# A change to a kernel

A Trainium2 kernel in raw Bass. Each change is traced through the code before it is run; then its result is given, and at the end why.

## The inputs

From the reference program:

~~~python
kernel_name = 'mk_flamingo_gated_d4_seqx_r4_7b1bfe'
~~~

The reference program's inputs, by name, type and shape:

~~~text
x: float32 [4, 512, 256]
ctx_1024: float32 [4, 512, 256]
mask_BxS2_if1: int32 [4, 512]
mask_BxS2_bk0: bool [4, 512]
g_xattn: float32 [4]
g_ffn: float32 [4]
L0_xattn_Wq: float32 [256, 256]
L0_xattn_bq: float32 [256]
L0_xattn_Wk: float32 [256, 256]
L0_xattn_bk: float32 [256]
L0_xattn_Wv: float32 [256, 256]
L0_xattn_bv: float32 [256]
L0_xattn_Wo: float32 [256, 256]
L0_xattn_bo: float32 [256]
L0_ffn_gate_w: float32 [64, 256]
L0_ffn_w_gate: float32 [64, 192, 256]
L0_ffn_w_up: float32 [64, 192, 256]
L0_ffn_w_down: float32 [64, 256, 192]
L1_xattn_igate_w: float32 [4, 768]
L1_xattn_igate_b: float32 [4]
L1_xattn_fgate_w: float32 [4, 768]
L1_xattn_fgate_b: float32 [4]
L1_xattn_out_w: float32 [256]
L1_ffn_w_router: float32 [256]
L1_ffn_W1: float32 [256, 1024]
L1_ffn_b1: float32 [1024]
L1_ffn_W2: float32 [1024, 256]
L1_ffn_b2: float32 [256]
L2_xattn_ln_g: float32 [256]
L2_xattn_ln_b: float32 [256]
L2_xattn_cln_g: float32 [256]
L2_xattn_cln_b: float32 [256]
L2_xattn_Wq: float32 [256, 1024]
L2_xattn_Wkv: float32 [256, 128]
L2_xattn_Wo: float32 [1024, 256]
L2_xattn_Wff1: float32 [256, 2048]
L2_xattn_Wff2: float32 [1024, 256]
L2_ffn_Wp1: float32 [256, 128]
L2_ffn_bp1: float32 [128]
L2_ffn_Wp2: float32 [128, 8]
L2_ffn_bp2: float32 [8]
L2_ffn_W1: float32 [8, 256, 512]
L2_ffn_b1: float32 [8, 512]
L2_ffn_W2: float32 [8, 512, 256]
L2_ffn_b2: float32 [8, 256]
L2_ffn_Wo: float32 [256, 256]
L2_ffn_bo: float32 [256]
L3_xattn_g1: float32 [256]
L3_xattn_b1: float32 [256]
L3_xattn_g2: float32 [256]
L3_xattn_b2: float32 [256]
L3_xattn_Wq: float32 [256, 1024]
L3_xattn_Wkv: float32 [256, 2048]
L3_xattn_Wout: float32 [1024, 256]
L3_ffn_weight: float32 [256, 256]
L3_ffn_bias: float32 [256]
~~~

## The kernel

This version passes the check below. Parts that the changes do not touch are left out, as marked.

~~~python
from contextlib import ExitStack, contextmanager
import concourse.bass as bass
import numpy as np
from concourse import mybir
F32 = mybir.dt.float32
BF16 = mybir.dt.bfloat16
I32 = mybir.dt.int32
U32 = mybir.dt.uint32
ALU = mybir.AluOpType
ACT = mybir.ActivationFunctionType
AX = mybir.AxisListType
P = 128
B, S, D = 4, 512, 256
NT = S // P
DC = D // P
TOK = B * S
# ... lines 17 to 21 left out
E, TOPK, CAP, INTER = 64, 8, 64, 192
PAIRS = E // 2
IH = INTER // 2
SLOTS = E * CAP
# ... lines 26 to 47 left out
        self.eng, self.sem, self.n = eng, sem, 0
# ... lines 49 to 52 left out
def layernorm_steps(nc, link, src, dst, stats, tiles=NT, twice=False):
    s6, mv, rstd, var, half = (x[:, 0:tiles] for x in stats)
    for t in range(tiles):
        last = nc.vector.bn_stats(s6[:, t, :], src[:, t, :])
        if t == tiles // 2 - 1:
# ... lines 58 to 60 left out
    for t in range(tiles):
        last = nc.vector.bn_aggr(mv[:, t, :], s6[:, t, :])
    link(last)
    def rsqrt():
        link(nc.vector.tensor_scalar(rstd.bitcast(I32), var.bitcast(I32), -0.5, RSQRT_BITS, mult, add))
        for _ in range(RSQRT_STEPS):
            link(nc.vector.tensor_tensor(half, var, rstd, mult))
            link(nc.vector.scalar_tensor_tensor(out=half, in0=half, scalar=-0.5, in1=rstd, op0=mult, op1=mult))
            link(nc.vector.scalar_tensor_tensor(out=rstd, in0=half, scalar=1.5, in1=rstd, op0=add, op1=mult))
# ... lines 70 to 72 left out
    if twice:
        first = mv[:, :, 1]
        link(nc.vector.tensor_tensor(half, mv[:, :, 1], rstd, mult))
        link(nc.vector.tensor_tensor(var, half, rstd, mult))
# ... lines 77 to 81 left out
    if tiles > NT:
# ... lines 83 to 85 left out
    for t in range(tiles):
        last = nc.vector.tensor_scalar(dst[:, t, :], src[:, t, :], mv[:, t, 0:1], rstd[:, t:t + 1],
                                       subtract, mult)
        if t == tiles // 2 - 1:
# ... lines 90 to 95 left out
def quantise(nc, link, src, tiles, amax, scale):
# ... lines 97 to 101 left out
    for t in range(tiles):
        last = nc.vector.tensor_scalar(src[:, t, :], src[:, t, :], amax[:, t:t + 1], ROUND, mult, add)
        if t == tiles // 2 - 1:
# ... lines 105 to 137 left out
        before, need, count = {}, [0], 0
# ... lines 139 to 147 left out
        before, need, _ = plan(background)
# ... lines 149 to 198 left out
        before, _, _ = plan(background)
# ... lines 200 to 267 left out
def attention_pairs(nc, sem, name, ps, ident, groups, banks, q_of, k_of, v_of, mask, bufs, out, jobs, slots,
# ... lines 269 to 296 left out
    def turned_at(p, half, j):
        n = p * U + half * HALF + (j if banks == 1 else 0)
        return n, (0 if banks == 1 else j)
    def turned_to(p, half, j):
        n, kb = turned_at(p, half, j)
# ... lines 302 to 306 left out
        before, need, need_values, count = {}, [0], [0], 0
# ... lines 308 to 321 left out
    def tensor(pe, background={}):
        before, need, need_values, _ = plan(background)
# ... lines 324 to 344 left out
        def turn(p, half):
            for j in range(2):
                n, kb = turned_at(p, half, j)
                if j == 0 or banks == 1:
                    pe.wait_ge(probs_ready[half], n // U * HALF + n % HALF + 1)
                if half:
# ... lines 351 to 372 left out
        for p in range(N):
# ... lines 374 to 378 left out
            for half, jobs_here in enumerate(halves(p, before)):
                turn(p, half)
# ... lines 381 to 383 left out
    def vector(v, background={}):
        before = plan(background)[0]
        done = [0]
        def keep_jobs(group):
            for job in group:
# ... lines 389 to 403 left out
        def invert(p, half):
            n = p * U + half * HALF
# ... lines 406 to 408 left out
        def divide(p, half):
            v.wait_ge(recip_ready, 2 * p + half + 1)
            for n in range(p * U + half * HALF, p * U + (half + 1) * HALF):
                x = probs[n % np_]
                nc.vector.tensor_scalar(x, x, recip[:, n % 8:n % 8 + 1], None, mult).then_inc(probs_ready[half], 1)
# ... lines 414 to 446 left out
    def scalar(act):
# ... lines 448 to 453 left out
        def keep_turned(p, half):
# ... lines 455 to 457 left out
            for j in range(2):
                act.wait_ge(turned, 4 * p + 2 * half + j + 1)
                nc.scalar.activation(turned_to(p, half, j), turned_from(j), ACT.Copy).then_inc(kept[half], 1)
# ... lines 461 to 483 left out
            last = nc.tensor.transpose(ps[:, 7, t * P:(t + 1) * P], src[:, t, c * P:(c + 1) * P], ident)
        return last
    return product, keep_it
def on_vector(gen, slots, ready):
    def one(v):
        next(gen)
    def rest(v):
        for last in gen:
            pass
        last.then_inc(ready, 1)
    return [(None, one)] * (slots - 1) + [(None, rest)]
def run_jobs(jobs, ready, kept):
    def tensor(pe):
        for n, job in enumerate(j for j in jobs if j[0] is not None):
            if n:
                pe.wait_ge(kept, n)
            job[0](pe).then_inc(ready, 1)
    def vector(v):
        n = 0
        for product, copy in jobs:
            if product is None:
                copy(v)
            else:
                n += 1
                v.wait_ge(ready, n)
                copy(v).then_inc(kept, 1)
    return tensor, vector
def spread(steps, jobs):
    assert len(steps) == len(jobs)
    at = {}
    for n, job in zip(steps, jobs):
        at.setdefault(n, []).append(job)
    return at
def program(nc, a, out):
    ctx = ExitStack()
    with ctx:
        every = []
        def sem(name, scope=ctx):
            s = scope.enter_context(nc.semaphore(name))
            every.append(s)
            return s
        def keep(name, shape, dt=F32):
            return ctx.enter_context(nc.sbuf_tensor(name, shape, dt))
        @contextmanager
        def zeroed(since):
            yield
            nums = sorted(s.num for s in every[since:])
            starts = [n for n in nums if n - 1 not in nums]
            ends = [n + 1 for n in nums if n + 1 not in nums]
            for start, end in zip(starts, ends):
                nc.sync.sem_clear(range(start, end))
            nc.all_engine_barrier()
        x_d = nc.dram_tensor("x_scratch", [B, P, NT, D], F32, kind="Internal").ap()
        rows_d = nc.dram_tensor("normed_rows", [TOK + P, D], F32, kind="Internal").ap()
        taken_d = nc.dram_tensor("slot_token", [SLOTS, 3], U32, kind="Internal").ap()
        y_d = nc.dram_tensor("expert_rows", [TOK * TOPK, D], F32, kind="Internal").ap()
        ps = ctx.enter_context(nc.psum_tensor("ps", [P, 8, BANK], F32))
        consts = keep("consts", [P, 4, P])
        gates = keep("gates", [P, 8])
        vec = keep("vec", [P, 5, D])
        wq3 = keep("wq3f", [P, DC, D], BF16)
        scale3 = keep("scale3f", [P, D])
        taken = keep("taken", [P, PAIRS, 3], U32)
        place8 = keep("place8", [P, 2, NT, TOPK], U32)
        info8 = keep("info8", [P, 2, NT, TOPK, 3], U32)
        zero_rows = keep("zero_rows", [P, D])
        ident, upper, ones = consts[:, 0, :], consts[:, 1, :], consts[:, 2, :]
        keyrow = consts[:, 3, 0:E]
        bo0, outw1, b21, bo2, bias3 = (vec[:, i, :] for i in range(5))
        xb = keep("xb", [P, NT, D])
        xn = keep("xn", [P, NT, D])
        xnT = keep("xnT", [P, DC, S])
        ctxT = keep("ctxT", [P, DC, S])
        s6 = keep("s6", [P, 16, 6])
        mv = keep("mv", [P, 16, 2])
        stats = (s6, mv, keep("rstd", [P, 16]), keep("var", [P, 16]), keep("half", [P, 16]))
        least = keep("least", [P, 8])
        sums = keep("sums", [P, 8])
        recip = keep("recip", [P, 8])
        tmp = keep("tmp", [P, 2, D])
        consts_in, gates_in, vec_in = sem("consts_in"), sem("gates_in"), sem("vec_in")
        scattered = sem("scattered")
        gates_ready = sem("gates_ready")
# ... lines 567 to 575 stand in the diff
        with nc.sbuf_tensor("early", [P, EARLY * PAIR_WORDS], F32) as early:
            early_in = [sem(f"early_in_{i}") for i in range(EARLY)]
            layer0(nc, a, sem, every, zeroed, locals())
            experts(nc, a, sem, locals())
        layer1(nc, a, sem, every, zeroed, locals())
        layers2to3(nc, a, sem, every, zeroed, locals(), out)
def pair_weights(store, i):
    at = i * PAIR_WORDS
    up = store[:, at:at + UP_WORDS].rearrange("p (c e f) -> p c e f", c=DC, e=2)
    down = store[0:IH, at + UP_WORDS:at + PAIR_WORDS].rearrange("p (j e d) -> p j e d", j=2, e=2)
    return up, down
def load_pair(sp, a, place, pair, came):
    up, down = place
    sp.dma_start(up, a["L0_wgu"][pair]).then_inc(came, 16)
    sp.dma_start(down, a["L0_wd"][pair]).then_inc(came, 16)
def layer0(nc, a, allocate, every, zeroed, G):
    ps, ident, upper, ones, keyrow = G["ps"], G["ident"], G["upper"], G["ones"], G["keyrow"]
    gates, bo0, stats, early, early_in, zero_rows = (G[k] for k in ("gates", "bo0", "stats", "early", "early_in", "zero_rows"))
    xn, xnT, x1n, x1nT = G["xn"], G["xnT"], G["xb"], G["ctxT"]
    x_d, rows_d, y_d, taken_d = (G[k] for k in ("x_d", "rows_d", "y_d", "taken_d"))
    consts, vec, no_token = (G[k] for k in ("consts", "vec", "no_token"))
    consts_in, gates_in, vec_in, gates_ready, fill_ready, fill_out = (
        G[k] for k in ("consts_in", "gates_in", "vec_in", "gates_ready", "fill_ready", "fill_out"))
    place8, info8, scattered, scatter = G["place8"], G["info8"], G["scattered"], G["scatter"]
    LAG = 7
    WIDE, RING = 3, 12
    XS = 3
    BLOCKS = B * H0 * NT
# ... lines 604 to 609 stand in the diff
        def sem(name):
            return allocate(name, ctx)
        raw = keep("raw0", [P, NT * TOPK * E])
        junk = raw[:, :].rearrange("p (t k e) -> p t k e", t=NT, k=TOPK)
        wv_raw = raw[:, 0:DC * H0 * HPAD].rearrange("p (c h d) -> p c h d", c=DC, h=H0)
        wq, wk = keep("wq0", [P, DC, D]), keep("wk0", [P, DC, D])
        wv = keep("wv0", [P, DC, H0, DK0])
        wo = keep("wo0", [P, DC, D])
        wgate = keep("wgate0", [P, DC, E])
        bqk = keep("bqk0", [P, 2, DC])
        k_raw, q_raw = keep("k0_raw", [P, DC, S]), keep("q0_raw", [P, DC, S])
        ones_row = keep("ones0_row", [1, S])
        zero_row = keep("zero0_row", [1, S])
        bv = keep("bv0", [P, H0, HPAD])
        gbo = keep("gbo0", [P, D])
        xr = [keep(f"x0_{i}", [P, NT, D]) for i in range(XS)]
        xbs = [xr[b % XS] for b in range(B)]
        maskr = [keep(f"mask0_{i}", [P, S], I32) for i in range(2)]
        masks = [maskr[b % 2] for b in range(B)]
        mask_f = keep("mask0_f", [P, S])
        mask_add = keep("mask0_add", [P, S])
        taken_words = [0]
        def shared(words):
            taken_words[0] += words
            assert taken_words[0] <= EARLY * PAIR_WORDS
            return early[:, taken_words[0] - words:taken_words[0]]
        qs = [shared(QUADS * S).rearrange("p (g s) -> p g s", g=QUADS) for _ in range(2)]
        kp = [shared(QUADS * S).rearrange("p (g s) -> p g s", g=QUADS) for _ in range(2)]
        vh = [shared(NT * H0 * HPAD).rearrange("p (t h d) -> p t h d", t=NT, h=H0) for _ in range(2)]
        pt = shared(RING * S).rearrange("p (n s) -> p n s", n=RING)
        ctxr = [shared(DC * S).rearrange("p (c s) -> p c s", c=DC) for _ in range(2)]
        ctxTs = [ctxr[b % 2] for b in range(B)]
        mh = keep("mh0", [P, 48])
        m4 = keep("m40", [P, NT, 4, HPAD])
        oT = [keep(f"oT0_{i}", [P, S]) for i in range(2)]
        r16 = keep("r16", [P, NT, 4])
        on = keep("on0", [P, NT, QUADS, 4 * DK0])
        onT = keep("onT0", [P, DC, S])
        x1 = keep("x1", [P, NT, D])
        lg = keep("lg", [P, NT, E])
        rep = keep("rep", [P, NT, E])
        sel = keep("sel", [P, NT, E])
        ex = keep("ex", [P, NT, E])
        valid = keep("valid", [P, NT, E])
        key = keep("key", [P, NT, E])
        before = keep("before", [P, NT + 1, E])
        m8 = keep("m8", [P, NT, TOPK])
        e8 = keep("e8", [P, NT, TOPK])
        k8 = keep("k8", [P, NT, TOPK])
        w8s = [info8.bitcast(F32)[:, i, :, :, 1] for i in range(2)]
        off8 = keep("off8", [P, NT, TOPK])
        negm = keep("negm", [P, NT])
        s8 = keep("s8", [P, NT])
        r8 = keep("r8", [P, NT])
        token_f = keep("token_f", [P, NT])
        rank_f = keep("rank_f", [P, NT, TOPK])
        since = len(every)
        x_in, ctx_in, mask_in = ([sem(f"{n}0_in_{b}") for b in range(B)] for n in ("x", "ctxT", "mask"))
        wk_in, wv_in, wq_in, w_in = (sem(n + "0_in") for n in ("wk", "wv", "wq", "w"))
        strips_zero, ones_in, wv_ready = sem("strips0_zero"), sem("ones0_in"), sem("wv0_ready")
        k_in, q_in = [sem(f"k0_in_{i}") for i in range(2)], [sem(f"q0_in_{i}") for i in range(2)]
        bias_ready, gbo_ready = sem("bias0_ready"), sem("gbo0_ready")
        order = sem("dve_order0")
        xn_ready = sem("xn0_ready")
        x_moved = sem("x0_moved")
        mask_ready = sem("mask0_ready")
        job_ready, job_kept = sem("job0_ready"), sem("job0_kept")
        scores_ready, scores_kept = sem("scores0_ready"), sem("scores0_kept")
        most_ready = sem("most0_ready")
        keys_ready, exp_ready = sem("keys0_ready"), sem("exp0_ready")
        av_done, av_kept = sem("av0_done"), sem("av0_kept")
        normed = sem("normed0")
        x1_ready, x1n_ready = sem("x1_ready"), sem("x1n_ready")
        rows_out, zeroed_out = sem("rows0_out"), sem("y_zero_out")
        chosen, exps = sem("chosen"), sem("exps0")
        before_ready = sem("before_ready")
        placed = sem("placed")
        link = Chain(nc.vector, order)
        base = [b * H0 * NT // WIDE for b in range(B)]
# ... lines 689 to 691 left out
        for b in range(B):
# ... lines 693 to 712 left out
        own_end = [(n, B - 1, i) for n in ("back", "project", "rows") for i in range(2)]
# ... lines 714 to 735 left out
        with zeroed(since), nc.Block() as block:
            @block.sync
            def _(sp):
# ... lines 739 to 748 left out
                        sp.dma_start(kp[b % 2][HPAD * s + ROW_MASK:HPAD * s + ROW_MASK + 1, :, :], every_group(mask_add[0:1, :])).then_inc(k_in[b % 2], 16)
                def query_strips(b):
                    sp.wait_ge(job_kept, nth["queries", b, 1] + 1)
                    if b >= 2:
                        sp.wait_ge(keys_ready, last_step((b - 2) * QUADS + 3) + 1)
                    strips(q_raw, qs[b % 2], q_in[b % 2])
                    if b >= 2:
                        for s in range(4):
                            sp.dma_start(qs[b % 2][HPAD * s + ROW_MAX:HPAD * s + ROW_MAX + 1, :, :], every_group(zero_row[0:1, :])).then_inc(q_in[b % 2], 16)
                sp.dma_start(xbs[0][:, :, :], a["x"][0]).then_inc(x_in[0], 16)
                sp.dma_start(wk[:, :, :], a["L0_wk"]).then_inc(wk_in, 16)
                sp.dma_start(consts[:, :, :], a["consts"]).then_inc(consts_in, 16)
                sp.dma_start(wq[:, :, :], a["L0_wq"]).then_inc(wq_in, 16)
                sp.dma_start(xbs[1][:, :, :], a["x"][1]).then_inc(x_in[1], 16)
                sp.wait_ge(strips_zero, 6)
                key_strips(0)
                query_strips(0)
                sp.dma_start(ctxTs[1][:, :, :], a["ctxT"][1]).then_inc(ctx_in[1], 16)
                sp.dma_start(masks[1][:, :], a["mask0"][1].partition_broadcast(P)).then_inc(mask_in[1], 16)
                sp.dma_start(xbs[2][:, :, :], a["x"][2]).then_inc(x_in[2], 16)
                sp.dma_start(wgate[:, :, :], a["L0_gate"]).then_inc(w_in, 16)
                sp.dma_start(token_f[:, :], a["token"]).then_inc(w_in, 16)
                for g in range(QUADS):
                    for s in range(4):
                        h, p = head(g, s), g % 2 * 4 * DK0 + s * DK0
                        sp.dma_start(wo[p:p + DK0, g // 2, :], a["L0_wo"][HPAD * (h % 4):HPAD * (h % 4) + DK0, h // 4, :]).then_inc(w_in, 16)
                sp.wait_ge(fill_ready, 4)
                sp.dma_start(rows_d[TOK:TOK + P, :], zero_rows[:, :]).then_inc(fill_out, 16)
                sp.dma_start(taken_d.rearrange("(p n) o -> p (n o)", p=P), no_token[:, :, :].rearrange("p n o -> p (n o)")).then_inc(fill_out, 16)
                y_zero = y_d.rearrange("(p i n) d -> i p n d", p=P, n=TOPK)
                for i in range(TOK // P):
                    sp.dma_start(y_zero[i], zero_rows[:, :].unsqueeze(1).broadcast_to([P, TOPK, D])).then_inc(zeroed_out, 16)
                def load(b):
                    sp.wait_ge(job_ready, nth["values", b - 2, 1] + 1)
                    sp.dma_start(ctxTs[b][:, :, :], a["ctxT"][b]).then_inc(ctx_in[b], 16)
                    sp.wait_ge(mask_ready, b - 1)
                    sp.dma_start(masks[b][:, :], a["mask0"][b].partition_broadcast(P)).then_inc(mask_in[b], 16)
                load(2)
                key_strips(1)
                query_strips(1)
                load(3)
                key_strips(2)
                query_strips(2)
                sp.wait_ge(x1_ready, 1)
                sp.dma_start(xbs[XS][:, :, :], a["x"][XS]).then_inc(x_in[XS], 16)
                for b in range(B):
                    if b == 1:
                        key_strips(3)
                        query_strips(3)
                    if b == B - 1:
                        sp.wait_ge(av_done, BLOCKS // 4)
                        for i in range(EARLY):
                            load_pair(sp, a, pair_weights(early, i), i, early_in[i])
                    sp.wait_ge(x1n_ready, b + 1)
                    sp.dma_start(x_d[b], x1[:, :, :]).then_inc(rows_out, 16)
                    sp.dma_start(rows_d[0:TOK, :].rearrange("(b t p) d -> b p t d", b=B, t=NT)[b],
                                 x1n[:, :, :]).then_inc(rows_out, 16)
                sp.wait_ge(rows_out, 32 * B)
                sp.wait_ge(zeroed_out, 16 * (TOK // P))
            @block.gpsimd
            def _(pool):
                def clear():
                    yield -40
                    for store in kp + qs:
                        nc.gpsimd.memset(store, 0.0).then_inc(strips_zero, 1)
                def move(b):
                    yield norm_time(b) + 4.5
                    pool.wait_ge(xn_ready, b + 1)
                    if b == 0:
                        pool.wait_ge(gbo_ready, 1)
                    for t in range(NT):
                        last = nc.gpsimd.tensor_tensor(xbs[b][:, t, :], xbs[b][:, t, :], gbo[:, :], add)
                    last.then_inc(x_moved, 1)
                def hand_out(b):
                    yield base[b] + 53
                    pool.wait_ge(placed, 2 * b + 1)
                    pool.wait_ge(fill_out, 32)
# ... lines 826 to 834 stand in the diff
                def begin(k):
                    if nth[k] and k not in own and k not in own_end:
                        pe.wait_ge(job_kept, nth[k])
                def scores():
                    for n in range(NSTEP + LAG):
                        yield n
                        if n == 0:
                            pe.wait_ge(job_kept, nth["queries", 0, 1] + 1)
                            pe.wait_ge(ones_in, 16 * 4 * QUADS)
                        if n < NSTEP:
                            if n:
                                pe.wait_ge(scores_kept, n)
                            for i in blocks(n):
                                b, g, qt, s = split(i)
                                if i % 64 == 0:
                                    pe.wait_ge(k_in[b % 2], 16 * (STRIP_MOVES + 4) * (b // 2 + 1))
                                    pe.wait_ge(q_in[b % 2], 16 * STRIP_MOVES * (b // 2 + 1) + 64 * (b // 2))
                                last = nc.tensor.matmul(ps[:, i % WIDE, :], qs[b % 2][rows(s), g, tok(qt)], kp[b % 2][rows(s), g, :],
                                                        start=True, stop=True)
                            last.then_inc(scores_ready, 1)
                        m = n - LAG
                        if m >= 0:
                            if m:
                                pe.wait_ge(exp_ready, m)
                            for i in blocks(m):
                                b, g, kc, s = split(i)
                                if i % 16 == 0:
                                    pe.wait_ge(job_kept, nth["most", b, g] + 1)
                                last = nc.tensor.matmul(ps[:, 3 + i % WIDE, :], kp[b % 2][rows(s), g, tok(kc)], qs[b % 2][rows(s), g, :],
                                                        start=True, stop=True)
                            last.then_inc(keys_ready, 1)
                def value_products():
                    for n in range(BLOCKS // 4):
                        b, g, kc = n // 16, n // 4 % 4, n % 4
                        yield (4 * n + 3) // WIDE + LAG + 1.3
                        if n % 16 == 0:
                            pe.wait_ge(job_kept, nth["values", b, 1] + 1)
                        if kc == 0 and n:
                            pe.wait_ge(av_kept, n // 4)
                        pe.wait_ge(exp_ready, (4 * n + 3) // WIDE + 1)
                        for s in range(4):
                            last = nc.tensor.matmul(ps[rows(s), 6, :], vh[b % 2][:, kc, head(g, s), :], pt[:, (4 * n + s) % RING, :],
                                                    start=kc == 0, stop=kc == 3)
                        last.then_inc(av_done, 1)
                def projections(b):
                    for i in range(2):
                        yield at["values", b, i]
                        k = ("values", b, i)
                        begin(k)
                        pe.wait_ge(wv_ready, 1)
                        pe.wait_ge(ctx_in[b], 16)
                        for u in range(2):
                            for c in range(DC):
                                last = nc.tensor.matmul(job(k)[:, u * D:(u + 1) * D], ctxTs[b][:, c, tok(2 * i + u)],
                                                        wv[:, c, :, :].rearrange("p h d -> p (h d)"), start=c == 0, stop=c == DC - 1)
                        last.then_inc(job_ready, 1)
                def key_projections(b):
                    for i in range(2):
                        k = ("keys", b, i)
                        yield at[k]
                        begin(k)
                        pe.wait_ge(wk_in, 32)
                        pe.wait_ge(ctx_in[b], 16)
                        for c in range(DC):
                            last = nc.tensor.matmul(job(k), wk[:, c, tok(i)], ctxTs[b][:, c, :], start=c == 0, stop=c == DC - 1)
                        last.then_inc(job_ready, 1)
                def query_projections(b):
                    for c in range(DC):
                        k = ("normed", b, c)
                        yield at[k]
                        begin(k)
                        pe.wait_ge(xn_ready, b + 1)
                        if b == 0:
                            pe.wait_ge(consts_in, 16)
                        for t in range(NT):
                            last = nc.tensor.transpose(job(k)[:, tok(t)], xn[:, t, c * P:(c + 1) * P], ident)
                        last.then_inc(job_ready, 1)
# ... lines 912 to 987 left out
                side_by_side(scores(), value_products(),
                             *[part(b) for b in range(B) for part in (projections, key_projections, query_projections,
                                                                      maxima, sums, result, route)])
            @block.scalar
            def _(act):
# ... lines 993 to 1019 left out
                def keep_values():
                    for n in range(B * QUADS):
# ... lines 1022 to 1053 left out
                side_by_side(opening(), exponents(), keep_values(), *[keep_jobs(b) for b in range(B)], *[routed(b) for b in range(B)])
            @block.vector
            def _(v):
                def opening():
# ... lines 1058 to 1074 left out
                    for i, value in enumerate((TOK * TOPK, 0, TOK)):
# ... lines 1076 to 1140 left out
                        last.then_inc(job_kept, 1)
                def norm(b):
                    yield norm_time(b)
                    v.wait_ge(x_in[b], 16)
                    if b:
                        v.wait_ge(job_ready, nth["normed", b - 1, 1] + 1)
                    for n, last in enumerate(layernorm_steps(nc, link, xbs[b], xn, stats)):
                        yield norm_time(b) + n * 0.45
                    last.then_inc(xn_ready, 1)
                def route(b):
                    t0 = base[b]
                    for i in range(2):
                        k = ("project", b, i)
                        yield at[k] + 0.3
                        v.wait_ge(x_moved, b + 1)
                        if b:
                            v.wait_ge(rows_out, 32 * b)
                        v.wait_ge(job_ready, nth[k] + 1)
                        last = nc.vector.scalar_tensor_tensor(out=x1[:, 2 * i:2 * i + 2, :], in0=job(k).rearrange("p (u d) -> p u d", u=2), scalar=gates[:, 0:1],
                                                              in1=xbs[b][:, 2 * i:2 * i + 2, :], op0=mult, op1=add)
                        last.then_inc(job_kept, 1)
                    v.wait_ge(job_kept, nth["project", b, 1] + 1)
                    nc.vector.memset(s8[:, 0:1], 0.0).then_inc(x1_ready, 1)
                    for n, last in enumerate(layernorm_steps(nc, link, x1, x1n, stats)):
                        yield t0 + 35.45 + n * 0.5
                    last.then_inc(x1n_ready, 1)
                    for c in range(DC):
                        k = ("rows", b, c)
                        yield at[k] + 0.3
                        v.wait_ge(job_ready, nth[k] + 1)
                        nc.vector.tensor_copy(x1nT[:, c, :], job(k)).then_inc(job_kept, 1)
                    k = ("logits", b, 0)
                    yield at[k] + 0.3
                    v.wait_ge(job_ready, nth[k] + 1)
                    for t in range(NT):
                        last = nc.vector.max(m8[:, t, :], by_tile(k)[:, t, :])
                    link(last)
                    nc.vector.tensor_copy(lg[:, :, :], by_tile(k)).then_inc(job_kept, 1)
                    v.wait_ge(job_kept, nth[k] + 1)
                    nc.vector.tensor_scalar(negm[:, :], m8[:, :, 0], -1.0, None, mult).then_inc(chosen, 1)
                    yield t0 + 41.3
                    v.wait_ge(chosen, b + 1)
                    for t in range(NT):
                        last = nc.vector.match_replace(rep[:, t, :], m8[:, t, :], lg[:, t, :], -FMAX)
                    link(last)
                    yield t0 + 41.9
                    link(nc.vector.tensor_tensor(sel[:, :, :], rep[:, :, :], lg[:, :, :], ALU.not_equal))
                    yield t0 + 42.5
                    for t in range(NT):
                        last = nc.vector.tensor_tensor(before[:, t + 1, :], before[:, t, :], sel[:, t, :], add)
                        if t < NT - 1:
                            link(last)
                    last.then_inc(before_ready, 1)
                    k = ("place", b, 0)
                    yield at[k] + 0.3
                    v.wait_ge(job_ready, nth[k] + 1)
                    nc.vector.scalar_tensor_tensor(out=valid[:, :, :], in0=by_tile(k), scalar=float(CAP), in1=sel[:, :, :],
                                                   op0=ALU.is_lt, op1=mult)
                    for t in range(NT):
                        last = nc.vector.scalar_tensor_tensor(out=key[:, t, :], in0=by_tile(k)[:, t, :], scalar=float(PAIRS),
                                                              in1=keyrow, op0=mult, op1=add)
                    last.then_inc(job_kept, 1)
                    yield t0 + 44.3
                    nc.vector.tensor_copy(before[:, 0, :], before[:, NT, :])
                    v.wait_ge(exps, b + 1)
                    link(nc.vector.reciprocal(r8[:, :], s8[:, :]))
                    v.wait_ge(job_kept, nth[k] + 1)
                    for t in range(NT):
                        last = nc.vector.scalar_tensor_tensor(out=ex[:, t, :], in0=ex[:, t, :], scalar=r8[:, t:t + 1],
                                                              in1=sel[:, t, :], op0=mult, op1=mult)
                    link(last)
                    yield t0 + 44.9
                    nc.vector.tensor_tensor(ex[:, :, :], ex[:, :, :], valid[:, :, :], mult)
                    link(nc.vector.tensor_tensor(key[:, :, :], key[:, :, :], valid[:, :, :], mult))
                    yield t0 + 45.5
                    for t in range(NT):
                        last = nc.vector.max(k8[:, t, :], key[:, t, :])
                    link(last)
                    place, info, w8 = place8[:, b % 2], info8[:, b % 2], w8s[b % 2]
                    if b >= 2:
                        v.wait_ge(scattered, (b - 1) * NT * TOPK * 16)
                    link(nc.vector.tensor_scalar(off8[:, :, :], k8[:, :, :], 0.0, float(2 * SLOTS), ALU.is_equal, mult))
                    if b == 0:
                        v.wait_ge(w_in, 16 * 18)
                        for k in range(TOPK):
                            last = nc.vector.tensor_scalar(rank_f[:, :, k], token_f[:, :], float(TOPK), float(k), mult, add)
                        link(last)
                    nc.vector.scalar_tensor_tensor(out=place, in0=k8[:, :, :], scalar=-1.0, in1=off8[:, :, :], op0=add, op1=add)
                    nc.vector.tensor_copy(info[:, :, :, 0], rank_f[:, :, :])
                    link(nc.vector.tensor_copy(info[:, :, :, 2], token_f[:, :].unsqueeze(2).broadcast_to([P, NT, TOPK])))
# ... lines 1231 to 1242 stand in the diff
def experts(nc, a, sem, G):
    ps, ident, taken, rows_d, taken_d, y_d = (G[k] for k in ("ps", "ident", "taken", "rows_d", "taken_d", "y_d"))
    ones, wq3, scale3, early, early_in = (G[k] for k in ("ones", "wq3", "scale3", "early", "early_in"))
    scattered, scatter = G["scattered"], G["scatter"]
    RING = 4
    MORE = 4
    WEIGHTS = EARLY + MORE
    with ExitStack() as ctx:
        def keep(name, shape, dt=F32, count=RING):
            return [ctx.enter_context(nc.sbuf_tensor(f"{name}_{i}", shape, dt)) for i in range(count)]
        more, = keep("more", [P, MORE * PAIR_WORDS], count=1)
        places = [pair_weights(early, i) for i in range(EARLY)] + [pair_weights(more, i) for i in range(MORE)]
        came = early_in + [sem(f"more_in_{i}") for i in range(MORE)]
        xg = keep("xg", [P, D])
        xgT = keep("xgT", [P, DC, P])
        h = keep("h", [P, INTER])
        hT = keep("hT", [IH, 2, P])
        y = keep("y", [P, D])
        weight = taken.bitcast(F32)
        w3 = ctx.enter_context(nc.sbuf_tensor("w3", [P, 2, D], F32))
        w3_d = ctx.enter_context(nc.sbuf_tensor("w3_d", [P, 2, P], F32))
        w3_s = ctx.enter_context(nc.sbuf_tensor("w3_s", [P, 4], F32))
        w3_in = sem("w3_in")
        w3_order, w3_ready, w3_turned, w3_kept = (sem(n) for n in ("w3_order", "w3_ready", "w3_turned", "w3_kept"))
        taken_in = sem("taken_in")
        rows_in = [sem(f"xg_in_{i}") for i in range(RING)]
        y_out = [sem(f"ye_out_{i}") for i in range(RING)]
        turned, xgT_ready, gu_ready, silu_ready, h_ready, h_turned, hT_ready, y_ready, y_kept = (
            sem(n) for n in ("xg_turned", "xgT_ready", "gu_ready", "silu_ready", "h_ready", "h_turned", "hT_ready",
                             "ye_ready", "ye_kept"))
        def loaded(n):
            return came[n % WEIGHTS], 32 * (n // WEIGHTS + 1)
        with nc.Block() as block:
            @block.sync
            def _(sp):
                sp.dma_start(w3[:, :, :], a["L3_w"]).then_inc(w3_in, 16)
                for n in range(EARLY, WEIGHTS):
                    load_pair(sp, a, places[n], n, came[n])
                sp.wait_ge(scattered, B * NT * TOPK * 16)
                sp.dma_start(taken[:, :, :].rearrange("p n o -> p (n o)"), taken_d.rearrange("(p n) o -> p (n o)", p=P)).then_inc(taken_in, 16)
                for n in range(WEIGHTS, PAIRS):
                    sp.wait_ge(y_ready, n - WEIGHTS + 1)
                    load_pair(sp, a, places[n % WEIGHTS], n, came[n % WEIGHTS])
                for i in range(RING):
                    sp.wait_ge(y_out[i], 16 * (PAIRS // RING))
            @block.gpsimd
            def _(pool):
                def gather(n):
                    if n >= RING:
                        pool.wait_ge(turned, n - RING + 1)
                    nc.gpsimd.indirect_dma_start(xg[n % RING][:, :], None, rows_d[:, :], bass.IndirectOffsetOnAxis(taken[:, n, 2:3], 0),
                                                 bounds_check=TOK + P - 1, oob_is_err=False).then_inc(rows_in[n % RING], 16)
                def hand_out(n):
                    pool.wait_ge(y_kept, n + 1)
                    nc.gpsimd.indirect_dma_start(y_d[:, :], bass.IndirectOffsetOnAxis(taken[:, n, 0:1], 0), y[n % RING][:, :], None,
                                                 bounds_check=TOK * TOPK - 1, oob_is_err=False).then_inc(y_out[n % RING], 16)
                scatter(B - 1, range(NT // 2, NT))
                pool.wait_ge(taken_in, 16)
                for n in range(RING):
                    gather(n)
                for n in range(PAIRS):
                    if n + RING < PAIRS:
                        gather(n + RING)
                    if n:
                        hand_out(n - 1)
                hand_out(PAIRS - 1)
            @block.tensor
            def _(pe):
                def turn(n):
                    pe.wait_ge(rows_in[n % RING], 16 * (n // RING + 1))
                    if n >= 2:
                        pe.wait_ge(xgT_ready, n - 1)
                    for c in range(DC):
                        last = nc.tensor.transpose(ps[:, n % 2, c * P:(c + 1) * P], xg[n % RING][:, c * P:(c + 1) * P], ident)
                    last.then_inc(turned, 1)
                def up(n):
                    pe.wait_ge(*loaded(n))
                    pe.wait_ge(xgT_ready, n + 1)
                    if n >= 2:
                        pe.wait_ge(h_ready, n - 1)
                    for c in range(DC):
                        for e in range(2):
                            last = nc.tensor.matmul(ps[e * CAP:(e + 1) * CAP, 2 + n % 2, 0:2 * INTER],
                                                    xgT[n % RING][:, c, e * CAP:(e + 1) * CAP], places[n % WEIGHTS][0][:, c, e, :],
                                                    start=c == 0, stop=c == DC - 1)
                    last.then_inc(gu_ready, 1)
                def turn_hidden(n):
                    pe.wait_ge(h_ready, n + 1)
                    if n >= 2:
                        pe.wait_ge(hT_ready, n - 1)
                    for j in range(2):
                        last = nc.tensor.transpose(ps[0:IH, 6 + n % 2, j * P:(j + 1) * P], h[n % RING][:, j * IH:(j + 1) * IH], ident)
                    last.then_inc(h_turned, 1)
                def down(n):
                    pe.wait_ge(hT_ready, n + 1)
                    if n >= 2:
                        pe.wait_ge(y_kept, n - 1)
                    for j in range(2):
                        for e in range(2):
                            last = nc.tensor.matmul(ps[e * CAP:(e + 1) * CAP, 4 + n % 2, 0:D], hT[n % RING][:, j, e * CAP:(e + 1) * CAP],
                                                    places[n % WEIGHTS][1][:, j, e, :], start=j == 0, stop=j == 1)
                    last.then_inc(y_ready, 1)
                pe.wait_ge(w3_ready, 1)
                for c in range(DC):
                    for o in range(2):
                        nc.tensor.transpose(ps[:, 6, c * D + o * P:c * D + (o + 1) * P], w3[:, o, c * P:(c + 1) * P], ident)
                for o in range(2):
                    last = nc.tensor.matmul(ps[:, 7, o * P:(o + 1) * P], ones, w3_d[:, o, :], start=True, stop=True)
                last.then_inc(w3_turned, 1)
                pe.wait_ge(w3_kept, 2)
                turn(0)
                for n in range(PAIRS):
                    if n + 1 < PAIRS:
                        turn(n + 1)
                    up(n)
                    if n >= 1:
                        turn_hidden(n - 1)
                    if n >= 2:
                        down(n - 2)
                turn_hidden(PAIRS - 1)
# ... lines 1363 to 1433 left out
def layer1(nc, a, allocate, every, zeroed, G):
# ... lines 1435 to 1441 left out
    with ExitStack() as ctx:
        def sem(name):
            return allocate(name, ctx)
# ... lines 1445 to 1457 left out
        statss = [G["stats"], tuple(keep(f"{n}_1", shape) for n, shape in (
            ("s6", [P, 16, 6]), ("mv", [P, 16, 2]), ("rstd", [P, 16]), ("var", [P, 16]), ("half", [P, 16])))]
# ... lines 1460 to 1462 left out
        yg = both("yg1", [P, TOPK, D])
# ... lines 1464 to 1480 left out
        Ls = [{n: sem(f"B{u}_{n}") for n in names} for u in range(PAIR)]
        def load_rows(sp, j, first_batch):
# ... lines 1483 to 1485 left out
            sp.dma_start(yg[j % 2][:, :, :], y_d.rearrange("(b t p k) d -> b t p k d", t=NT, p=P, k=TOPK)[first_batch + u, t])\
# ... lines 1487 to 1513 left out
        for pair in range(B // PAIR):
            with zeroed(since), nc.Block() as block:
                @block.sync
                def _(sp):
# ... lines 1518 to 1522 left out
                    if pair < B // PAIR - 1:
# ... lines 1524 to 1687 left out
                def _(v):
# ... lines 1689 to 1806 left out
                    side_by_side(part(0), part(1), *([next_sums()] if pair < B // PAIR - 1 else []))
def layers2to3(nc, a, sem, every, zeroed, G, out):
# ... lines 1809 to 1812 left out
    with ExitStack() as ctx:
# ... lines 1814 to 1929 left out
        def r2_turn(n, tiles):
            nc.tensor.wait_ge(R["xn_ready"], n)
            for c in range(DC):
                for t in tiles:
# ... lines 1934 to 2132 left out
        def linear_jobs():
            def keep_x(c):
                return lambda v: nc.vector.tensor_copy(xqT[:, c, :], ps[:, 7, :])
            def linear(half):
                def product(pe):
                    for t in (2 * half, 2 * half + 1):
# ... lines 2139 to 2142 left out
                def scaled(v):
                    for t in (2 * half, 2 * half + 1):
# ... lines 2145 to 2149 left out
                def residual(v):
                    for t in (2 * half, 2 * half + 1):
                        link(nc.vector.tensor_tensor(tmp[:, t % 2, :], tmp[:, t % 2, :], bias3, add))
                    for t in (2 * half, 2 * half + 1):
# ... lines 2154 to 2156 left out
                    v.wait_ge(Q["x_ready"], half + 1)
# ... lines 2158 to 2218 left out
        with nc.Fori(0, B - 1) as b, zeroed(since), nc.Block() as block:
# ... lines 2220 to 2248 left out
        with nc.Block() as block:
            @block.sync
            def _(sp):
                store(sp, B - 1)
# ... lines 2253 to 2263 left out
def kernel(**inputs):
# ... lines 2265 to 2273 left out
    def tiles(x):
        return x.reshape(B, NT, P, D).transpose(0, 2, 1, 3)
# ... lines 2276 to 2296 left out
    arrays = {
# ... lines 2298 to 2304 left out
        "x": tiles(i["x"]),
        "ctx": tiles(i["ctx_1024"]),
        "ctxT": i["ctx_1024"].transpose(0, 2, 1).reshape(B, DC, P, S).transpose(0, 2, 1, 3),
# ... lines 2308 to 2353 left out
    out = nc.dram_tensor("out_0", (B, P, NT, D), F32, kind="ExternalOutput").ap()
    program(nc, aps, out)
    r = _run(nc, [feed], core_ids=[0])
    return r.results[0]["out_0"].reshape(B, P, NT, D).transpose(0, 2, 1, 3).reshape(B, S, D)
~~~

## The check

Each version is built for the chip and then run in the instruction-level simulator with its race detector on. The run must end, and the outputs must be finite and agree with the reference within bounds. A version can fail by a data race, a semaphore race, a deadlock, NaN or inf, wrong values, a read of memory that it has not written, or a refusal by the build. The simulator fills memory that was never written with NaN and refuses most reads of bytes that still belong to an earlier tile. The race detector takes semaphore waits and drains, with what follows from them, as order. Queue order serves between TensorE's matmuls and transposes, except in the row-tile case below; on another engine it does not order a compute instruction's write after an earlier compute instruction's read, whatever the distance. It also counts as data races, when nothing orders them, two engines on one PSUM bank and 32-partition quadrant, reads included; two matmuls from different row tiles of one tiling mode into one bank and quadrant; and two Pool instructions in which different Q7 cores both read or both write the same 16 partitions, the cores being counted from each operand's start partition. A wait on an engine's compute instruction covers its earlier compute instructions. Most reads of SBUF or PSUM bytes last written under another tensor's name are refused, padding included.

## Change 1, to the kernel above

~~~diff
--- before.py
+++ after.py
@@ -567,9 +567,12 @@
         fill_ready = sem("fill_ready")
         fill_out = sem("fill_out")
         no_token = keep("no_token", [P, PAIRS, 3], U32)
-        def scatter(b, tiles):
+        def scatter(b, tiles, in_flight=None):
             for t in tiles:
                 for k in range(TOPK):
+                    n = (b * NT + t) * TOPK + k
+                    if in_flight and n >= in_flight:
+                        nc.gpsimd.wait_ge(scattered, (n - in_flight + 1) * 16)
                     nc.gpsimd.indirect_dma_start(
                         taken_d[:, :], bass.IndirectOffsetOnAxis(place8[:, b % 2, t, k:k + 1], 0), info8[:, b % 2, t, k, :], None,
                         bounds_check=SLOTS - 1, oob_is_err=False).then_inc(scattered, 16)
@@ -604,6 +607,7 @@
     NSTEP = -(-BLOCKS // WIDE)
     ROW_MASK, ROW_MAX = DK0, DK0 + 1
     STRIP_MOVES = 8
+    IN_FLIGHT = 8
     with ExitStack() as ctx:
         def keep(name, shape, dt=F32):
             return ctx.enter_context(nc.sbuf_tensor(name, shape, dt))
@@ -826,9 +830,7 @@
                     for t in range(NT if b < B - 1 else NT // 2):
                         if t == NT // 2:
                             pool.wait_ge(placed, 2 * b + 2)
-                        scatter(b, [t])
-                        if b < B - 2:
-                            pool.wait_ge(scattered, (b * NT + t + 1) * TOPK * 16)
+                        scatter(b, [t], IN_FLIGHT)
                 side_by_side(clear(), *[move(b) for b in range(B)], *[hand_out(b) for b in range(B)])
             @block.tensor
             def _(pe):
@@ -1231,12 +1233,14 @@
                     nc.vector.tensor_scalar(rank_f[:, :, :], rank_f[:, :, :], float(S * TOPK), None, add)
                     nc.vector.tensor_scalar(token_f[:, :], token_f[:, :], float(S), None, add)
                     for half in range(2):
-                        yield t0 + 46.3 + half
+                        yield t0 + 46.3 + 1.5 * half
                         some = slice(2 * half, 2 * half + 2)
                         many = [P, 2, TOPK, E]
                         link(nc.vector.tensor_tensor(junk[:, some], key[:, some, :].unsqueeze(2).broadcast_to(many),
                                                      k8[:, some, :].unsqueeze(3).broadcast_to(many), ALU.is_equal))
+                        yield t0 + 46.8 + 1.5 * half
                         link(nc.vector.tensor_tensor(junk[:, some], junk[:, some], ex[:, some, :].unsqueeze(2).broadcast_to(many), mult))
+                        yield t0 + 47.3 + 1.5 * half
                         nc.vector.tensor_reduce(w8[:, some, :], junk[:, some], AX.X, add).then_inc(placed, 1)
                 side_by_side(opening(), searches(), *[part(b) for b in range(B) for part in (
                     keep_maxima, divide, mask, keep_keys, keep_values, norm, route)])
~~~

### Trace

1. The diff, hunk by hunk.
- Hunk 1: `scatter` gains `in_flight=None`. It computes `n = (b * NT + t) * TOPK + k` and may put a Pool wait on `scattered` before each indirect DMA. It touches `taken_d`, `place8`, `info8` and `scattered`.
- Hunk 2: the constant `IN_FLIGHT = 8` in `layer0`.
- Hunk 3: `hand_out` passes `IN_FLIGHT` and loses `if b < B - 2: pool.wait_ge(scattered, (b * NT + t + 1) * TOPK * 16)`.
- Hunk 4: in `route` on Vector, the yields of the two halves become 46.3 and 47.8, with new yields at +46.8/+47.3 and +48.3/+48.8 between the `junk` instructions. It touches `junk`, `key`, `k8`, `ex`, `w8` and `placed`.

2. Indices of hunk 1. NT=4 and TOPK=8, so each batch issues 32 DMAs, n = 32b to 32b+31. First trips: n=0..7 have no wait. n=8 (b=0, t=1, k=0) waits for (8-8+1)*16 = 16, and n=9 for 32. Middle: n=32 (b=1, t=0, k=0) waits for 25*16 = 400, and n=39 for 512. The last in `layer0` is b=3, t=1, k=7, n=111, which waits for 104*16 = 1664, with 111*16 = 1776 possible by then. Each target is below what has been issued, so each is reached by DMAs already on their way. The call in `experts`, `scatter(B - 1, range(NT // 2, NT))`, has `in_flight=None` and adds no wait. Names: `scattered` is created before `scatter`, and `IN_FLIGHT` stands in the scope enclosing `hand_out`.

3. Can a new Pool wait hang? `hand_out(b)` waits `placed` at 2b+1 and 2b+2, and then only for its own earlier DMAs. Those DMAs need no later Pool instruction to finish. For b=0 and 1 the old waits asked for more than the new ones (128 after the first tile, against 16 before the first DMA of the second). For b=2 and 3 the added waits depend only on DMAs already issued. No cycle arises here.

4. Hunk 4: does another generator slip between the `junk` instructions and break them? Both tensor_tensor instructions are wrapped in `link`, the code's chain on `order`, so the reads of `junk` follow its writes; the body of Chain is left out. `junk` is a view of `raw0`, shared with `wv_raw`, whose use is loading at the start. The values `key` and `k8` are rewritten only by `route(b+1)`. The bases are 0, 21, 42 and 64, so its `ex` and `key` work comes near t0+21+44, well after t0+48.8. `w8` is a local of each generator. Each half still raises `placed` by one from its reduction, so the meaning of 2b+1 and 2b+2 stays. Nothing is found here; the hunk only lets other Vector work in.

5. The removed waits of hunk 3. In the old code, after tile t of batches 0 and 1, Pool waited for the full total of everything it had issued: 128, 256, 384, 512 for b=0, then 640 up to 1024 for b=1. At each wait no later DMA existed, so a value could only mean that all of them had landed. In particular DMA 32 was issued only after `scattered` had reached 512, and DMA 64 only after 1024.

6. Who else waits on `scattered`? Vector in `route`: `if b >= 2: v.wait_ge(scattered, (b - 1) * NT * TOPK * 16)`. For b=2 this is 512, meant as "DMAs 0..31 have read `place8[:, 0]` and `info8[:, 0]`". For b=3 it is 1024, meant for DMAs 0..63. After it, Vector writes `place` through `out=place`, the columns of `info`, and later `w8`, all in the slot b % 2. SyncE in `experts` waits for 128*16 = 2048, the full total, which stays unambiguous.

7. Is 512 still unambiguous? DMA 32 is issued once `scattered` reaches 400, DMA 33 at 416, DMA 38 at 496. Take DMAs 0..30 complete: 31*16 = 496. DMAs 32..38 may then all be issued, and each posts up to 16 increments as its engines finish. Sixteen increments from DMA 32, or a mixture from 32..38, bring the semaphore to 512 while DMA 31 has not finished. The Trainium skill's DMA page says completion is not ordered between DMAs, not even on one queue, and warns that two in flight on one semaphore can pass a wait early. So the wait at 512 can be met by increments of batch 0 or of batch 1. The same holds at 1024: n=64 is issued at 57*16 = 912.

8. Does some other wait put the b=1 DMAs after the end of b=0? `hand_out(1)` waits `placed` at 3, raised by Vector's `route(1)`. `route(1)` does not wait on `scattered`, because its guard is `b >= 2`. `fill_out` at 32 concerns the filling stores only. `move(b)` waits `xn_ready` and `gbo_ready`. No printed line puts back the dropped order.

9. The new Pool waits on their own. At n=8, Pool waits for 16 with DMAs 0..7 all in flight. Any of the eight, or sixteen increments from several, can satisfy it. The wait was meant to bound outstanding transfers, and its value does not name DMA 0. It is a wait that different increments can meet, at the first execution of the added line. This comes long before the Vector wait of b=2.

10. Would a data race show earlier? The destinations in `taken_d` depend on the routing and were already written by eight DMAs at once in the old code. The pair that newly lacks order is the read of `info8[:, 0]` or `place8[:, 0]` by DMA 31 or one near it, against Vector's write for b=2. It follows from the ambiguous wait at 512 and lies later than the Pool wait for n=8. With typical timing, batch 0's transfers are long finished when Vector writes, so the values would probably be right.

11. Weighing. No new operand, space or shape is at issue, and no hang or unwritten read turned up. The fault met first is the ambiguous semaphore wait of `nc.gpsimd.wait_ge(scattered, (n - in_flight + 1) * 16)` at n=8, present on every schedule as a missing order; the waits at 512 and 1024 share it. The lost data order on `info8` and `place8` ranks second. The remaining doubt is whether the detector takes DMAs of one Pool queue as finishing in order. The forecast is a semaphore race.

Verdict before the run: it fails with a semaphore race (chance of passing: 14 in 100).

### Result

The version failed with a semaphore race.

~~~text
SemaphoreRace: Pool (I-296) waits for semaphore $103 scattered >= 16, which can be met by Pool (I-272) (incremented it to 16) and also by Pool (I-293) (incremented it to 128): on hardware the wait may pass after either.
~~~

## Trying a fix

Step 9 found this fault: at n=8 the wait for `scattered` >= 16 follows I-272 (to 16) through I-293 (to 128), eight unordered DMAs. Step 7 extends it to Vector's 512 and 1024. Each of the eight in-flight slots needs its own semaphore, with every wait adapted.

~~~diff
--- before.py
+++ after.py
@@ -563,5 +563,5 @@
         tmp = keep("tmp", [P, 2, D])
         consts_in, gates_in, vec_in = sem("consts_in"), sem("gates_in"), sem("vec_in")
-        scattered = sem("scattered")
+        scattered = [sem(f"scattered_{i}") for i in range(8)]
         gates_ready = sem("gates_ready")
         fill_ready = sem("fill_ready")
@@ -573,8 +573,8 @@
                     n = (b * NT + t) * TOPK + k
                     if in_flight and n >= in_flight:
-                        nc.gpsimd.wait_ge(scattered, (n - in_flight + 1) * 16)
+                        nc.gpsimd.wait_ge(scattered[(n - in_flight) % len(scattered)], ((n - in_flight) // len(scattered) + 1) * 16)
                     nc.gpsimd.indirect_dma_start(
                         taken_d[:, :], bass.IndirectOffsetOnAxis(place8[:, b % 2, t, k:k + 1], 0), info8[:, b % 2, t, k, :], None,
-                        bounds_check=SLOTS - 1, oob_is_err=False).then_inc(scattered, 16)
+                        bounds_check=SLOTS - 1, oob_is_err=False).then_inc(scattered[n % len(scattered)], 16)
         with nc.sbuf_tensor("early", [P, EARLY * PAIR_WORDS], F32) as early:
             early_in = [sem(f"early_in_{i}") for i in range(EARLY)]
@@ -608,5 +608,5 @@
     ROW_MASK, ROW_MAX = DK0, DK0 + 1
     STRIP_MOVES = 8
-    IN_FLIGHT = 8
+    IN_FLIGHT = len(scattered)
     with ExitStack() as ctx:
         def keep(name, shape, dt=F32):
@@ -1221,5 +1221,6 @@
                     place, info, w8 = place8[:, b % 2], info8[:, b % 2], w8s[b % 2]
                     if b >= 2:
-                        v.wait_ge(scattered, (b - 1) * NT * TOPK * 16)
+                        for slot in scattered:
+                            v.wait_ge(slot, (b - 1) * NT * TOPK * 16 // len(scattered))
                     link(nc.vector.tensor_scalar(off8[:, :, :], k8[:, :, :], 0.0, float(2 * SLOTS), ALU.is_equal, mult))
                     if b == 0:
@@ -1283,5 +1284,6 @@
                 for n in range(EARLY, WEIGHTS):
                     load_pair(sp, a, places[n], n, came[n])
-                sp.wait_ge(scattered, B * NT * TOPK * 16)
+                for slot in scattered:
+                    sp.wait_ge(slot, B * NT * TOPK * 16 // len(scattered))
                 sp.dma_start(taken[:, :, :].rearrange("p n o -> p (n o)"), taken_d.rearrange("(p n) o -> p (n o)", p=P)).then_inc(taken_in, 16)
                 for n in range(WEIGHTS, PAIRS):
~~~

In `layer0` a slot's next DMA is issued only after its previous one is counted, so Vector's 64 and 128 per slot name the right DMAs. The unthrottled scatters in `experts` come after those counts, and SyncE waits for each slot's full 256. Seven more semaphores are the new risk, with later layers' totals left out; a left-out use of `scattered` or a race from the finer Vector yields is less likely. Chance of passing: 86 in 100.

The patched version passed the check.

The run confirms that eight semaphores remove the race with the window of eight kept in `layer0`; the patched version was not run on a chip. This cures the fault: each slot's Pool wait names one DMA, and Vector's and SyncE's waits are adapted. It costs seven more semaphores, and eight waits in place of one on Vector (batches 2 and 3) and on SyncE. The new Vector yields ran only together with the rest, so they are not proven alone.

## Why change 1 failed

A wait for a count of DMA increments is safe from an uncounted DMA increment only if that increment is ordered after the wait or after the increments counted. The Trainium skill's DMA page gives the ground: a DMA's sixteen increments come from engines that finish independently, so a later DMA's increments on one engine can land before an earlier DMA's on another. Before the change, the waits in batches 0 and 1 asked for everything issued so far.

On a chip the n=8 wait alone guards no printed buffer. The Vector wait at 512 does: increments of n=32 to 38 can stand in for n=31, and `place8` or `info8` may be overwritten before it is read. By the DMA page that is possible, though unlikely in time (not run).

The trace in hindsight. Step 9 decided it, with DMAs 0 to 7 in flight at the wait for 16. The result settles the doubt left in step 11 for this wait: the detector does not take the increments of these DMAs of one Pool queue on `scattered` as landing in order. The second fault, from steps 7 and 10, is absent from the patched version: n=32 to 39 are each issued only after their slot's semaphore reaches 64, and n=64 to 71 only after 128, the values for which Vector waits. Step 4 relied on Chain, whose body is left out. Step 3 passes over the wait for `fill_out` and gives `hand_out(3)` a wait at 2b+2 that its loop, which ends at `NT // 2`, does not reach; neither changes its conclusion.

To carry over. When a wait for everything issued so far becomes a sliding window over DMAs on one semaphore, check whether later DMAs in flight can supply the count; then recheck every other engine's wait on that semaphore.
